# Re-ordering the top-k attention pipeline: tensor, scalar and vector schedules within a pair of query tiles

A Trainium2 kernel in raw Bass, reviewed for correctness before it was run.

## The reference

~~~python
import numpy as np
import jax
import jax.numpy as jnp
def _softmax(x, axis=-1):
    return jax.nn.softmax(x, axis=axis)
def _gelu(x):
    return jax.nn.gelu(x, approximate=True)
def _silu(x):
    return jax.nn.silu(x)
def _sigmoid(x):
    return jax.nn.sigmoid(x)
def _layernorm(x, axis=-1, eps=1e-05):
    m = jnp.mean(x, axis=axis, keepdims=True)
    v = jnp.var(x, axis=axis, keepdims=True)
    return (x - m) / jnp.sqrt(v + eps)
def _scatter_add(tgt, idx, src, axis=0):
    return tgt.at[idx].add(src)
def _segment_sum(src, seg, n):
    return jax.ops.segment_sum(src, seg, n)
kernel_name = 'mk_conv_seq_d2_conv_nchw512_r2_3fd8e4'
def setup_inputs(seed: int=0):
    np.random.seed(seed)
    _w = jnp.asarray
    def _rec_inputs():
        import jax
        import jax.numpy as jnp
        _gk = jax.random.key(seed)
        x = -0.0006537 + 1.001 * jax.random.normal(jax.random.fold_in(_gk, 1), (2, 256, 48, 48), jnp.float32)
        return x
    x = _rec_inputs()
    def _L0_conv_setup():
        import jax, jax.numpy as jnp
        import numpy as np
        HEADS = 8
        DHEAD = 32
        TOPK = 64
        EPS = 1e-05
        def _conv1x1(x, Wm, b):
            return jnp.einsum('bchw,oc->bohw', x, Wm) + b[None, :, None, None]
        def _batchnorm(y, g, b):
            m = y.mean(axis=(0, 2, 3), keepdims=True)
            v = y.var(axis=(0, 2, 3), keepdims=True)
            return (y - m) * jax.lax.rsqrt(v + EPS) * g[None, :, None, None] + b[None, :, None, None]
        def _forward(x, Wq, bq, Wk, bk, Wv, bv, Wo, bo, W1, b1, g1, be1, W2, b2, g2, be2):
            B, C, H, W = x.shape
            N = H * W
            def heads(y):
                return y.reshape(B, HEADS, DHEAD, N).transpose(0, 1, 3, 2)
            q = heads(_conv1x1(x, Wq, bq))
            k = heads(_conv1x1(x, Wk, bk))
            v = heads(_conv1x1(x, Wv, bv))
            scores = jnp.einsum('bhnd,bhmd->bhnm', q, k) * DHEAD ** (-0.5)
            kth = jax.lax.top_k(scores, TOPK)[0][..., -1:]
            masked = jnp.where(scores >= kth, scores, jnp.finfo(scores.dtype).min)
            attn = jax.nn.softmax(masked, axis=-1)
            o = jnp.einsum('bhnm,bhmd->bhnd', attn, v)
            o = o.transpose(0, 1, 3, 2).reshape(B, C, H, W)
            o = _conv1x1(o, Wo, bo) + x
            h1 = jax.nn.relu(_batchnorm(_conv1x1(o, W1, b1), g1, be1))
            h2 = _batchnorm(_conv1x1(h1, W2, b2), g2, be2)
            return h2 + o
        key = jax.random.key(seed)
        ks = jax.random.split(key, 20)
        B, C, H, W = (2, 256, 48, 48)
        MLP = 1024
        def w(k, shape, fan_in):
            return (jax.random.normal(k, shape, jnp.float32) / np.sqrt(fan_in)).astype(jnp.float32)
        x = jax.random.normal(ks[0], (B, C, H, W), jnp.float32)
        return {'x': x, 'Wq': w(ks[1], (C, C), C), 'bq': jnp.zeros((C,), jnp.float32), 'Wk': w(ks[2], (C, C), C), 'bk': jnp.zeros((C,), jnp.float32), 'Wv': w(ks[3], (C, C), C), 'bv': jnp.zeros((C,), jnp.float32), 'Wo': w(ks[4], (C, C), C), 'bo': jnp.zeros((C,), jnp.float32), 'W1': w(ks[5], (MLP, C), C), 'b1': jnp.zeros((MLP,), jnp.float32), 'g1': jnp.ones((MLP,), jnp.float32), 'be1': jnp.zeros((MLP,), jnp.float32), 'W2': w(ks[6], (C, MLP), MLP), 'b2': jnp.zeros((C,), jnp.float32), 'g2': jnp.ones((C,), jnp.float32), 'be2': jnp.zeros((C,), jnp.float32)}
    _L0_conv_all = _L0_conv_setup()
    _L0_conv_in = {k: v for k, v in _L0_conv_all.items() if k in ('Wq', 'bq', 'Wk', 'bk', 'Wv', 'bv', 'Wo', 'bo', 'W1', 'b1', 'g1', 'be1', 'W2', 'b2', 'g2', 'be2')}
    del _L0_conv_all
    def _L1_conv_setup():
        import jax, jax.numpy as jnp
        import numpy as np
        HEADS = 8
        DIM_HEAD = 32
        key = jax.random.key(seed)
        k1, k2, k3 = jax.random.split(key, 3)
        dim = 256
        hidden = HEADS * DIM_HEAD
        x = jax.random.normal(k1, (2, dim, 48, 48), dtype=jnp.float32)
        g = jnp.ones((1, dim, 1, 1), dtype=jnp.float32)
        w_qkv = jax.random.normal(k2, (hidden * 3, dim), dtype=jnp.float32) * dim ** (-0.5)
        w_out = jax.random.normal(k3, (dim, hidden), dtype=jnp.float32) * hidden ** (-0.5)
        b_out = jnp.zeros((dim,), dtype=jnp.float32)
        return {'x': x, 'g': g, 'w_qkv': w_qkv, 'w_out': w_out, 'b_out': b_out}
    _L1_conv_all = _L1_conv_setup()
    _L1_conv_in = {k: v for k, v in _L1_conv_all.items() if k in ('g', 'w_qkv', 'w_out', 'b_out')}
    del _L1_conv_all
    return {'x': x, 'L0_conv_Wq': _L0_conv_in['Wq'], 'L0_conv_bq': _L0_conv_in['bq'], 'L0_conv_Wk': _L0_conv_in['Wk'], 'L0_conv_bk': _L0_conv_in['bk'], 'L0_conv_Wv': _L0_conv_in['Wv'], 'L0_conv_bv': _L0_conv_in['bv'], 'L0_conv_Wo': _L0_conv_in['Wo'], 'L0_conv_bo': _L0_conv_in['bo'], 'L0_conv_W1': _L0_conv_in['W1'], 'L0_conv_b1': _L0_conv_in['b1'], 'L0_conv_g1': _L0_conv_in['g1'], 'L0_conv_be1': _L0_conv_in['be1'], 'L0_conv_W2': _L0_conv_in['W2'], 'L0_conv_b2': _L0_conv_in['b2'], 'L0_conv_g2': _L0_conv_in['g2'], 'L0_conv_be2': _L0_conv_in['be2'], 'L1_conv_g': _L1_conv_in['g'], 'L1_conv_w_qkv': _L1_conv_in['w_qkv'], 'L1_conv_w_out': _L1_conv_in['w_out'], 'L1_conv_b_out': _L1_conv_in['b_out']}
def reference(x, L0_conv_Wq, L0_conv_bq, L0_conv_Wk, L0_conv_bk, L0_conv_Wv, L0_conv_bv, L0_conv_Wo, L0_conv_bo, L0_conv_W1, L0_conv_b1, L0_conv_g1, L0_conv_be1, L0_conv_W2, L0_conv_b2, L0_conv_g2, L0_conv_be2, L1_conv_g, L1_conv_w_qkv, L1_conv_w_out, L1_conv_b_out):
    import jax
    import jax.numpy as jnp
    def _L0_conv_ref(x, Wq, bq, Wk, bk, Wv, bv, Wo, bo, W1, b1, g1, be1, W2, b2, g2, be2):
        import jax, jax.numpy as jnp
        import numpy as np
        HEADS = 8
        DHEAD = 32
        TOPK = 64
        EPS = 1e-05
        def _conv1x1(x, Wm, b):
            return jnp.einsum('bchw,oc->bohw', x, Wm) + b[None, :, None, None]
        def _batchnorm(y, g, b):
            m = y.mean(axis=(0, 2, 3), keepdims=True)
            v = y.var(axis=(0, 2, 3), keepdims=True)
            return (y - m) * jax.lax.rsqrt(v + EPS) * g[None, :, None, None] + b[None, :, None, None]
        def _forward(x, Wq, bq, Wk, bk, Wv, bv, Wo, bo, W1, b1, g1, be1, W2, b2, g2, be2):
            B, C, H, W = x.shape
            N = H * W
            def heads(y):
                return y.reshape(B, HEADS, DHEAD, N).transpose(0, 1, 3, 2)
            q = heads(_conv1x1(x, Wq, bq))
            k = heads(_conv1x1(x, Wk, bk))
            v = heads(_conv1x1(x, Wv, bv))
            scores = jnp.einsum('bhnd,bhmd->bhnm', q, k) * DHEAD ** (-0.5)
            kth = jax.lax.top_k(scores, TOPK)[0][..., -1:]
            masked = jnp.where(scores >= kth, scores, jnp.finfo(scores.dtype).min)
            attn = jax.nn.softmax(masked, axis=-1)
            o = jnp.einsum('bhnm,bhmd->bhnd', attn, v)
            o = o.transpose(0, 1, 3, 2).reshape(B, C, H, W)
            o = _conv1x1(o, Wo, bo) + x
            h1 = jax.nn.relu(_batchnorm(_conv1x1(o, W1, b1), g1, be1))
            h2 = _batchnorm(_conv1x1(h1, W2, b2), g2, be2)
            return h2 + o
        return _forward(x, Wq, bq, Wk, bk, Wv, bv, Wo, bo, W1, b1, g1, be1, W2, b2, g2, be2)
    def _L1_conv_ref(x, g, w_qkv, w_out, b_out):
        import jax, jax.numpy as jnp
        import numpy as np
        HEADS = 8
        DIM_HEAD = 32
        b, c, H, W = x.shape
        N = H * W
        scale = DIM_HEAD ** (-0.5)
        l2 = jnp.sqrt(jnp.sum(x * x, axis=1, keepdims=True))
        xn = x / jnp.maximum(l2, 1e-12) * g * float(c) ** 0.5
        qkv = jnp.einsum('oc,bchw->bohw', w_qkv, xn)
        q, k, v = jnp.split(qkv, 3, axis=1)
        rs = lambda t: t.reshape(b, HEADS, DIM_HEAD, N)
        q, k, v = (rs(q) * scale, rs(k), rs(v))
        sim = jnp.einsum('bhdi,bhdj->bhij', q, k)
        attn = jax.nn.softmax(sim, axis=-1)
        out = jnp.einsum('bhij,bhdj->bhdi', attn, v)
        out = out.reshape(b, HEADS * DIM_HEAD, H, W)
        return jnp.einsum('oc,bchw->bohw', w_out, out) + b_out[None, :, None, None] + x
    def _gn(v, G=32, eps=1e-05):
        B_, C_, H_, W_ = v.shape
        g = v.reshape(B_, G, C_ // G, H_, W_)
        m = jnp.mean(g, axis=(2, 3, 4), keepdims=True)
        s = jnp.var(g, axis=(2, 3, 4), keepdims=True)
        return ((g - m) / jnp.sqrt(s + eps)).reshape(v.shape)
    def _ln_c(v, eps=1e-06):
        m = jnp.mean(v, axis=1, keepdims=True)
        s = jnp.var(v, axis=1, keepdims=True)
        return (v - m) / jnp.sqrt(s + eps)
    def _ln_t(v, eps=1e-05):
        m = jnp.mean(v, axis=-1, keepdims=True)
        s = jnp.var(v, axis=-1, keepdims=True)
        return (v - m) / jnp.sqrt(s + eps)
    def _to_tokens(v):
        B_, C_, H_, W_ = v.shape
        return v.reshape(B_, C_, H_ * W_).transpose(0, 2, 1)
    def _from_tokens(t, like):
        B_, C_, H_, W_ = like.shape
        return t.transpose(0, 2, 1).reshape(B_, C_, H_, W_)
    x = _L0_conv_ref(x, L0_conv_Wq, L0_conv_bq, L0_conv_Wk, L0_conv_bk, L0_conv_Wv, L0_conv_bv, L0_conv_Wo, L0_conv_bo, L0_conv_W1, L0_conv_b1, L0_conv_g1, L0_conv_be1, L0_conv_W2, L0_conv_b2, L0_conv_g2, L0_conv_be2)
    x = _L1_conv_ref(x, L1_conv_g, L1_conv_w_qkv, L1_conv_w_out, L1_conv_b_out)
    return x
_drawn_inputs = setup_inputs
def setup_inputs(seed=0):
    import zlib
    import numpy as np
    out = dict(_drawn_inputs(seed))
    spreads = {'L0_conv_bq': (0.0, 0.1),
     'L0_conv_bk': (0.0, 0.1),
     'L0_conv_bv': (0.0, 0.1),
     'L0_conv_bo': (0.0, 0.1),
     'L0_conv_b1': (0.0, 0.1),
     'L0_conv_g1': (1.0, 0.2),
     'L0_conv_be1': (0.0, 0.1),
     'L0_conv_b2': (0.0, 0.1),
     'L0_conv_g2': (1.0, 0.2),
     'L0_conv_be2': (0.0, 0.1),
     'L1_conv_g': (1.0, 0.2),
     'L1_conv_b_out': (0.0, 0.1)}
    factors = {}
    for name, (base, spread) in spreads.items():
        noise = np.random.default_rng([zlib.crc32(name.encode()), seed]).standard_normal(out[name].shape)
        drawn = base * np.exp(spread * noise) if base else spread * noise
        out[name] = jnp.asarray(drawn.astype(out[name].dtype))
    for name, factor in factors.items():
        out[name] = (out[name] * factor).astype(out[name].dtype)
    return out
~~~

## The kernel before

This version passed the check below.

Parts that the change does not touch are left out, as marked.

~~~python
from contextlib import ExitStack
import numpy as np
import concourse.bass as bass
from concourse import mybir
F32 = mybir.dt.float32
F32R = mybir.dt.float32r
I32 = mybir.dt.int32
ALU = mybir.AluOpType
ACT = mybir.ActivationFunctionType
AX = mybir.AxisListType
P = 128
B, C, N = 2, 256, 48 * 48
KC = C // P
HEADS, D = 8, 32
MLP = 1024
MT = MLP // P
TOPK = 64
BN_EPS = 1e-5
SCALE = float(D) ** -0.5
BANK = 512
PAIR = 2 * P
PAIRS = N // PAIR
MCH = N // P
ALL_PAIRS = B * HEADS * PAIRS
CHUNK = 36
CHUNKS = N // CHUNK
KEEP = 3
REST = 8
ROUNDS = TOPK // 8
LOWEST = -3.0e38
STEEP = 2.0 ** 60
SCOLS = [(c, min(BANK, N - c)) for c in range(0, N, BANK)]
TGROUPS = [(m, min(4, MCH - m)) for m in range(0, MCH, 4)]
NTG = len(TGROUPS)
def cols(start, n):
    return slice(start, start + n) if isinstance(start, int) else bass.ds(start, n)
class Tally:
# ... lines 38 to 41 left out
def constants(nc, ctx):
    sb = lambda name, shape, dt=F32: ctx.enter_context(nc.sbuf_tensor(name, shape, dt))
# ... lines 44 to 48 left out
    made = ctx.enter_context(nc.semaphore("constants_made"))
    Tally.semaphore = ctx.enter_context(nc.semaphore("waits_alone"))
# ... lines 51 to 66 left out
def project_heads(nc, xs, w_q, w_k, w_v, q_parts, k_parts, v_all, x=None, biases=None):
    CW = BANK
    NCH = B * N // CW
    ctx = ExitStack()
    with ctx:
        layer = "p0_" if biases else "p1_"
        sb = lambda name, shape, dt=F32: ctx.enter_context(nc.sbuf_tensor(layer + name, shape, dt))
        sem = lambda name: ctx.enter_context(nc.semaphore(layer + name))
        SLOTS = 4
# ... lines 76 to 78 left out
        ps = [ctx.enter_context(nc.psum_tensor(f"{layer}ps{n}", [P, BANK], F32)) for n in range(SLOTS)]
        ps_v = [ctx.enter_context(nc.psum_tensor(f"{layer}ps_v{n}", [P, C], F32)) for n in range(2)]
# ... lines 81 to 132 left out
        def _(act):
            if biases:
                act.wait_ge(bias_loaded, 48)
            for n, (c, t, oc) in enumerate(pieces):
# ... lines 137 to 139 left out
                if biases:
                    act.activation(high[n % SLOTS][:, :], ps[n % SLOTS][:, :], ACT.Identity,
                                   bias=bias[:, t, oc:oc + 1]).then_inc(high_ready, 1)
                else:
# ... lines 144 to 162 left out
HEAD_TILES = B * MCH
AHEAD_Q = 3
# ... lines 165 to 173 left out
def attention_top(nc, cst, q_parts, k_parts, v_all, o_all):
    ctx = ExitStack()
    with ctx:
        sb = lambda name, shape, dt=F32: ctx.enter_context(nc.sbuf_tensor("a_" + name, shape, dt))
        sem = lambda name: ctx.enter_context(nc.semaphore("a_" + name))
# ... lines 179 to 193 left out
        sums = sb("sums", [P, 2])
        one_by_sum = [sb(f"one_by_sum{n}", [P, 2]) for n in range(2)]
        parts = sb("parts", [P, PAIR])
        ps_s = ctx.enter_context(nc.psum_tensor("a_ps_s", [P, 5 * BANK], F32))
        ps_t = [ctx.enter_context(nc.psum_tensor(f"a_ps_t{n}", [P, BANK], F32)) for n in range(2)]
        ps_o = ctx.enter_context(nc.psum_tensor("a_ps_o", [P, BANK], F32))
        O_COL, FLAG_COL = PAIR, PAIR + 2 * D
        k_loaded, v_ready = [sem(f"k_loaded{b}") for b in range(B)], sem("v_ready")
        q_loaded = [sem(f"q_loaded{n}") for n in range(AHEAD_Q)]
        buffers_set = sem("buffers_set")
        scores_done, scores_kept = sem("scores_done"), sem("scores_kept")
        tops_taken, dve_order = sem("tops_taken"), sem("dve_order")
        beyond_ready, beyond_counted, any_ready = sem("beyond_ready"), sem("beyond_counted"), sem("any_ready")
        kth_ready = sem("kth_ready")
        penalty_ready, masked_ready, probs_ready = sem("penalty_ready"), sem("masked_ready"), sem("probs_ready")
        turned, turned_kept = sem("turned"), sem("turned_kept")
        weighed, parts_ready, added, o_kept = sem("weighed"), sem("parts_ready"), sem("added"), sem("o_kept")
        inverse_ready = sem("inverse_ready")
        HEAD_PAIRS = B * PAIRS
        block = ctx.enter_context(nc.Block())
        @block.sync
        def _(sync):
# ... lines 216 to 220 left out
            def per_head(h, h_next):
                for pair in range(HEAD_PAIRS):
                    sync.wait_ge(scores_done, h * HEAD_TILES + 2 * pair + 2)
                    then = pair + AHEAD_Q
                    load_query_parts(sync, q_ring, q_parts, h if then < HEAD_PAIRS else h_next,
                                     then % HEAD_PAIRS, q_loaded)
                    if pair % PAIRS == PAIRS - 1:
                        b = pair // PAIRS
                        load_key_parts(sync, k_stack, k_parts, h_next, b, k_loaded[b])
            with sync.Fori(0, HEADS - 1) as h:
                per_head(h, h + 1)
            per_head(HEADS - 1, HEADS - 1)
            for n in range(AHEAD_Q):
                sync.wait_ge(q_loaded[n], 32 * (HEADS * HEAD_PAIRS // AHEAD_Q + 1))
            for b in range(B):
                sync.wait_ge(k_loaded[b], 64 * (HEADS + 1))
        @block.tensor
        def _(pe):
            pe.sem_inc(parts_ready, 1)
            pe.sem_inc(o_kept, 1)
            def score(s, h, tile, first=False):
                ahead, s = divmod(s, HEAD_TILES)
                b, pair = s // MCH, s // 2
                if s % 2 == 0:
                    pe.wait_ge(q_loaded[pair % AHEAD_Q],
                               (h + ahead) * (32 * HEAD_PAIRS // AHEAD_Q) + 32 * (pair // AHEAD_Q + 1))
                if s % MCH == 0:
                    pe.wait_ge(k_loaded[b], (h + ahead) * 64 + 64)
                if not first:
                    pe.wait_ge(scores_kept, tile)
                for c, n in SCOLS:
                    last = pe.matmul(ps_s[:, c:c + n], q_ring[pair % AHEAD_Q][:, P * (s % 2):P * (s % 2) + P],
                                     k_stack[b][:, c:c + n], start=True, stop=True)
                last.then_inc(scores_done, 1)
            def turn(s, g):
                m0, n = TGROUPS[g]
                for m in range(n):
                    last = pe.transpose(ps_t[(NTG * s + g) % 2][:, P * m:P * m + P],
                                        probs[s % 2][:, P * (m0 + m):P * (m0 + m) + P], cst["ident"][:, :])
                last.then_inc(turned, 1)
            def weigh(s, g, tile):
                pe.wait_ge(turned_kept, tile * NTG + g + 1)
                m0, n = TGROUPS[g]
                for m in range(m0, m0 + n):
                    rows = slice(D * (m % 4), D * (m % 4) + D)
                    last = pe.matmul(ps_o[rows, P * (s % 2):P * (s % 2) + P], v_s[s // MCH][:, m, :], probs_t[:, m, :],
                                     start=m < 4, stop=m + 4 >= MCH)
                if g == NTG - 1:
                    last.then_inc(weighed, 1)
            def count_beyond(pair):
                pe.wait_ge(beyond_ready, pair + 1)
                for u in range(2):
                    last = pe.matmul(ps_o[0:1, FLAG_COL:FLAG_COL + 1], beyond[:, u:u + 1], cst["ones"][:, 0:1],
                                     start=u == 0, stop=u == 1)
                last.then_inc(beyond_counted, 1)
            def add_quadrants(pair):
                pe.wait_ge(parts_ready, pair + 2)
                pe.wait_ge(o_kept, pair + 1)
                for u in range(2):
                    last = pe.matmul(ps_o[:, O_COL + D * u:O_COL + D * u + D], parts[:, P * u:P * u + P],
                                     cst["add_up"][:, :], start=True, stop=True)
                last.then_inc(added, 1)
            score(0, 0, 0, first=True)
            for s in range(1, 5):
                score(s, 0, s)
            count_beyond(0)
            with pe.Fori(0, HEADS) as h:
                for p in range(HEAD_PAIRS):
                    pair, tile, s = h * HEAD_PAIRS + p, h * HEAD_TILES + 2 * p, 2 * p
                    pe.wait_ge(probs_ready, tile + 1)
                    turn(s, 0)
                    turn(s, 1)
                    score(s + 5, h, tile + 5)
                    if p % PAIRS == 0:
                        pe.wait_ge(v_ready, h * B + p // PAIRS + 1)
                    pe.wait_ge(parts_ready, pair + 1)
                    for g in range(NTG):
                        weigh(s, g, tile)
                        if g + 2 < NTG:
                            turn(s, g + 2)
                        if g == 3:
                            score(s + 6, h, tile + 6)
                            pe.wait_ge(probs_ready, tile + 2)
                            turn(s + 1, 0)
                    turn(s + 1, 1)
                    for g in range(NTG):
                        weigh(s + 1, g, tile + 1)
                        if g + 2 < NTG:
                            turn(s + 1, g + 2)
                    add_quadrants(pair)
                    count_beyond(pair + 1)
        @block.scalar
        def _(act):
            def keep_scores(s, tile):
                act.wait_ge(scores_done, tile + 1)
                act.activation(scores_all[:, s % 4, :], ps_s[:, 0:N], ACT.Copy).then_inc(scores_kept, 1)
            def exponentials(s, tile, parity):
                act.wait_ge(masked_ready, tile + 1)
                act.activation(probs[s % 2][:, :], probs[s % 2][:, :], ACT.Exp, scale=SCALE,
                               bias=minus_max[parity][:, s % 2:s % 2 + 1], accum_out=sums[:, s % 2:s % 2 + 1]
                               ).then_inc(probs_ready, 1)
            def keep_turned(s, g, tile):
                m0, n = TGROUPS[g]
                act.wait_ge(turned, tile * NTG + g + 1)
                act.activation(probs_t[:, m0:m0 + n, :],
                               ps_t[(NTG * s + g) % 2][:, 0:n * P].rearrange("p (m q) -> p m q", q=P),
                               ACT.Copy).then_inc(turned_kept, 1)
            def penalty(u, parity):
                act.activation(probs[u][:, :], scores_all[:, 2 * parity + u, :], ACT.Relu, scale=-STEEP,
                               bias=steep_kth[parity][:, u:u + 1]).then_inc(penalty_ready, 1)
            def keep_any(pair):
                act.wait_ge(beyond_counted, pair + 1)
                act.activation(any_missed[:, :].bitcast(F32), ps_o[0:1, FLAG_COL:FLAG_COL + 1],
                               ACT.Copy).then_inc(any_ready, 1)
            for s in range(4):
                keep_scores(s, s)
            keep_any(0)
            act.wait_ge(kth_ready, 1)
            for u in range(2):
                penalty(u, 0)
            with act.Fori(0, HEADS) as h:
                for p in range(HEAD_PAIRS):
                    pair, tile, s, parity = h * HEAD_PAIRS + p, h * HEAD_TILES + 2 * p, 2 * p, p % 2
                    exponentials(s, tile, parity)
                    keep_scores(s + 4, tile + 4)
                    keep_turned(s, 0, tile)
                    keep_turned(s, 1, tile)
                    exponentials(s + 1, tile + 1, parity)
                    keep_turned(s, 2, tile)
                    keep_scores(s + 5, tile + 5)
                    for g in range(3, NTG):
                        keep_turned(s, g, tile)
                    for g in range(NTG):
                        keep_turned(s + 1, g, tile + 1)
                    act.wait_ge(weighed, tile + MCH + 3)
                    act.activation(parts[:, :], ps_o[:, 0:PAIR], ACT.Copy).then_inc(parts_ready, 1)
                    keep_any(pair + 1)
                    act.wait_ge(inverse_ready, pair + 1)
                    act.wait_ge(added, pair + 1)
                    for u in range(2):
                        last = act.activation(o_all[:, s + u, cols(h * D, D)], ps_o[:, O_COL + D * u:O_COL + D * u + D],
                                              ACT.Identity, scale=one_by_sum[parity][:, u:u + 1])
                    last.then_inc(o_kept, 1)
                    act.wait_ge(kth_ready, pair + 2)
                    for u in range(2):
                        penalty(u, 1 - parity)
        @block.gpsimd
        def _(pool):
            pool.sem_inc(weighed, MCH + 1)
            with pool.Fori(0, HEADS) as h:
                for p in range(HEAD_PAIRS):
                    tile = h * HEAD_TILES + 2 * p
                    if p % PAIRS == 0:
                        b = p // PAIRS
                        wait_alone(pool, weighed, h * HEAD_TILES + b * MCH + 1)
                        pool.tensor_copy(v_s[b][:, :, :],
                                         v_all[:, b * MCH:b * MCH + MCH, cols(h * D, D)]).then_inc(v_ready, 1)
                    for u in range(2):
                        pool.wait_ge(penalty_ready, tile + u + 1)
                        pool.tensor_tensor(probs[u][:, :], scores_all[:, 2 * (p % 2) + u, :], probs[u][:, :],
                                           ALU.subtract).then_inc(masked_ready, 1)
        @block.vector
        def _(dve):
            at = {"n": 0}
            def counted(instruction):
                at["n"] += 1
                instruction.then_inc(dve_order, 1)
                return at["n"]
            after = lambda n: dve.wait_ge(dve_order, n)
            def chunk_tops(tile, s, between=lambda c: None):
                wait_alone(dve, scores_kept, tile + 1)
                for c in range(CHUNKS):
                    last = dve.max(top8[:, s % 2, c, :], scores_all[:, s % 4, CHUNK * c:CHUNK * c + CHUNK])
                    if c < CHUNKS - 1:
                        between(c)
                last.then_inc(tops_taken, 1)
            def select(pair):
                at["n"] = 0
                wait_alone(dve, tops_taken, 2 * pair + 2)
# ... lines 400 to 425 left out
            def mark_beyond(c):
# ... lines 427 to 429 left out
                if c == 3:
                    after(at["n"])
                    dve.tensor_tensor(beyond[:, :], beyond[:, :], best[:, :, TOPK - 1],
                                      ALU.is_gt).then_inc(beyond_ready, 1)
            def hand_on(pair, parity):
                dve.sem_clear(dve_order)
                wait_alone(dve, any_ready, pair + 1)
                doubtful = dve.value_load(any_missed[0:1, 0:1], min_val=0, max_val=0x44000000)
                with dve.If(doubtful > 0):
                    for u in range(2):
                        dve.tensor_scalar(scratch[:, :], scores_all[:, 2 * parity + u, :],
                                          best[:, u, TOPK - 1:TOPK], None, ALU.is_gt, ALU.add,
                                          accum_out=above[:, u:u + 1])
                        dve.drain()
                    dve.tensor_scalar(above[:, :], above[:, :], TOPK - 0.5, None, ALU.is_gt)
                    for stage in range(4):
                        dve.drain()
                        any_of(above[:, :], stage)
                    dve.drain()
                    again = dve.value_load(any_above[0:1, 0:1], min_val=0, max_val=1)
                    with dve.If(again > 0):
                        with dve.Fori(0, 2) as u:
                            dve.tensor_copy(scratch[:, :], scores_all[:, cols(u + 2 * parity, 1), :])
                            with dve.Fori(0, ROUNDS) as r:
                                dve.drain()
                                dve.max(eight[:, :], scratch[:, :])
                                dve.drain()
                                dve.tensor_copy(best[:, cols(u, 1), cols(r * 8, 8)], eight[:, :])
                                dve.match_replace(scratch[:, :], eight[:, :], scratch[:, :], LOWEST)
                            dve.drain()
                    dve.drain()
                dve.tensor_scalar(steep_kth[parity][:, :], best[:, :, TOPK - 1], STEEP, None, ALU.mult)
                dve.tensor_scalar(minus_max[parity][:, :], best[:, :, 0], -SCALE, None,
                                  ALU.mult).then_inc(kth_ready, 1)
            def invert_sums(tile, pair, parity):
                wait_alone(dve, probs_ready, tile + 2)
                dve.reciprocal(one_by_sum[parity][:, :], sums[:, :]).then_inc(inverse_ready, 1)
            dve.memset(flag[:, :], 0.0)
            dve.memset(top8[:, :, CHUNKS:CHUNKS + REST, 1:KEEP], LOWEST).then_inc(buffers_set, 1)
            dve.wait_ge(buffers_set, 1)
            def pair_step(pair, tile, p, first=False, last=False):
                chunk_tops(tile + 1, 2 * p + 1)
                select(pair)
                after(at["n"])
                def between(c):
                    mark_beyond(c)
                    if c == 40 and not first:
                        invert_sums(tile - 2, pair - 1, (p - 1) % 2)
                if last:
                    for c in (1, 3, 40):
                        between(c)
                else:
                    chunk_tops(tile + 2, 2 * p + 2, between)
                hand_on(pair, p % 2)
            chunk_tops(0, 0)
            pair_step(0, 0, 0, first=True)
            with dve.Fori(0, HEADS - 1) as h:
                for p in range(1, HEAD_PAIRS + 1):
                    pair_step(h * HEAD_PAIRS + p, h * HEAD_TILES + 2 * p, p)
            for p in range(1, HEAD_PAIRS):
                pair_step((HEADS - 1) * HEAD_PAIRS + p, (HEADS - 1) * HEAD_TILES + 2 * p, p,
                          last=p == HEAD_PAIRS - 1)
            invert_sums(HEADS * HEAD_TILES - 2, ALL_PAIRS - 1, 1)
            dve.sem_inc(beyond_ready, 1)
            dve.sem_inc(kth_ready, 1)
def project_out(nc, cst, xs, o_all, x, w_o, b_o):
    CW = BANK
    NCH = B * N // CW
    ctx = ExitStack()
    with ctx:
        sb = lambda name, shape, dt=F32: ctx.enter_context(nc.sbuf_tensor("r_" + name, shape, dt))
        sem = lambda name: ctx.enter_context(nc.semaphore("r_" + name))
        w, bias = sb("w", [P, KC, C]), sb("bias", [P, KC])
        a = [sb(f"a{n}", [P, KC, CW]) for n in range(2)]
        ps_t = [ctx.enter_context(nc.psum_tensor(f"r_ps_t{n}", [P, CW], F32)) for n in range(4)]
        ps = [ctx.enter_context(nc.psum_tensor(f"r_ps{n}", [P, CW], F32)) for n in range(4)]
        w_loaded, x_loaded = sem("w_loaded"), [sem(f"x_loaded{b}") for b in range(B)]
        turned, a_ready, proj_done, added = sem("turned"), sem("a_ready"), sem("proj_done"), sem("added")
        xf = xs[:, :, :, :].rearrange("p k b n -> p k (b n)")
        block = ctx.enter_context(nc.Block())
        @block.sync
        def _(sync):
            sync.dma_start(w[:, :, :], w_o.rearrange("(k p) o -> p k o", p=P)).then_inc(w_loaded, 16)
            sync.dma_start(bias[:, :], b_o).then_inc(w_loaded, 16)
            for b in range(B):
                for kc in range(KC):
                    sync.dma_start(xs[:, kc, b, :], x[b, kc * P:kc * P + P, :]).then_inc(x_loaded[b], 16)
        @block.tensor
        def _(pe):
            def turn(c):
                for kc in range(KC):
                    n = KC * c + kc
                    if n >= 4:
                        pe.wait_ge(a_ready, n - 3)
                    for m in range(4):
                        last = pe.transpose(ps_t[n % 4][:, P * m:P * m + P],
                                            o_all[:, 4 * c + m, P * kc:P * kc + P], cst["ident"][:, :])
                    last.then_inc(turned, 1)
            turn(0)
            pe.wait_ge(w_loaded, 32)
            for c in range(NCH):
                if c + 1 < NCH:
                    turn(c + 1)
                pe.wait_ge(a_ready, KC * c + KC)
                for oc in range(KC):
                    n = KC * c + oc
                    if n >= 4:
                        pe.wait_ge(added, n - 3)
                    for kc in range(KC):
                        last = pe.matmul(ps[n % 4][:, :], w[:, kc, P * oc:P * oc + P], a[c % 2][:, kc, :],
# ... lines 540 to 551 left out
        def _(dve):
            dve.wait_ge(w_loaded, 32)
            dve.wait_ge(x_loaded[0], 16 * KC)
            for c in range(NCH):
                if c * CW + CW > N and c * CW <= N:
                    dve.wait_ge(x_loaded[1], 16 * KC)
                for oc in range(KC):
# ... lines 559 to 561 left out
                    dve.scalar_tensor_tensor(x_c, ps[n % 4][:, :], bias[:, oc:oc + 1], x_c,
                                             ALU.add, ALU.add).then_inc(added, 1)
def mlp(nc, cst, xs, x1, w_1, b_1, g_1, be_1, w_2, b_2, g_2, be_2, g_rms):
    CW = BANK
    NCH = B * N // CW
    ctx = ExitStack()
    with ctx:
        sb = lambda name, shape, dt=F32: ctx.enter_context(nc.sbuf_tensor("m_" + name, shape, dt))
        sem = lambda name: ctx.enter_context(nc.semaphore("m_" + name))
# ... lines 571 to 580 left out
        ps_o = ctx.enter_context(nc.psum_tensor("m_ps_o", [P, KC, BANK], F32))
        ps_h = [ctx.enter_context(nc.psum_tensor(f"m_ps_h{n}", [P, BANK], F32)) for n in range(4)]
# ... lines 583 to 607 left out
        def _(pe):
            def hidden(c):
                for mt in range(MT):
                    pe.wait_ge(hid_kept, c * MT + mt + 1)
                    for kc in range(KC):
                        last = pe.matmul(ps_h[mt % 4][:, :], w1_s[:, kc, P * mt:P * mt + P],
                                         xf[:, kc, cols(c * CW, CW)], start=kc == 0, stop=kc == KC - 1)
                    last.then_inc(hid_done, 1)
            pe.wait_ge(w1_loaded, 16)
# ... lines 617 to 619 left out
            with pe.Fori(0, NCH) as c:
                for oc in range(KC):
                    pe.wait_ge(y_kept, c * KC + oc + 1)
                    for mt in range(MT):
                        if oc == 0:
                            pe.wait_ge(relu_done, c * MT + mt + 1)
                        last = pe.matmul(ps_o[:, oc, :], w2_s[:, mt, P * oc:P * oc + P], hid[:, c, mt, :],
                                         start=mt == 0, stop=mt == MT - 1)
                    last.then_inc(y_done, 1)
# ... lines 629 to 636 left out
        def _(act):
# ... lines 638 to 641 left out
            with act.Fori(0, NCH) as c:
                for mt in range(MT):
                    act.wait_ge(hid_done, c * MT + mt + 1)
                    act.activation(hid[:, c, mt, :], ps_h[mt % 4][:, :], ACT.Identity,
                                   bias=vec["b_1"][:, mt:mt + 1]).then_inc(hid_kept, 1)
            act.wait_ge(var1_ready, 1)
            act.activation(mean1[:, :, 1], mean1[:, :, 1], ACT.Sqrt).then_inc(dev1_ready, 1)
            act.wait_ge(bn1_ready, 1)
            def relu(c):
                for mt in range(MT):
                    act.activation(hid[:, c, mt, :], hid[:, c, mt, :], ACT.Relu, scale=scale1[:, mt:mt + 1],
                                   bias=shift1[:, mt:mt + 1]).then_inc(relu_done, 1)
            def keep_y(c):
                for oc in range(KC):
                    act.wait_ge(y_done, c * KC + KC)
                    act.activation(hid[:, c, oc, :], ps_o[:, oc, :], ACT.Identity,
                                   bias=vec["b_2"][:, oc:oc + 1]).then_inc(y_kept, 1)
            relu(0)
# ... lines 660 to 666 left out
            with act.Fori(0, NCH) as c:
                for kc in range(KC):
                    last = act.activation(hid[:, c, kc, :], hid[:, c, kc, :], ACT.Identity,
                                          scale=scale2[:, kc:kc + 1], bias=shift2[:, kc:kc + 1])
                last.then_inc(y_scaled, 1)
# ... lines 672 to 678 left out
        def _(dve):
            def hidden_stats(c):
# ... lines 681 to 683 left out
                return last
            def batchnorm(blocks, stats, mean, gamma, beta, scale, shift, var_ready, dev_ready, ready, order):
                for m in range(blocks):
                    last = dve.bn_aggr(mean[:, m, :], stats[:, m, :])
# ... lines 688 to 690 left out
                dve.wait_ge(dev_ready, 1)
                dve.reciprocal(scale[:, :], mean[:, :, 1]).then_inc(bn_order, 1)
                dve.wait_ge(bn_order, order + 2)
                dve.tensor_tensor(scale[:, :], scale[:, :], gamma[:, :], ALU.mult).then_inc(bn_order, 1)
                dve.wait_ge(bn_order, order + 3)
                dve.tensor_tensor(shift[:, :], mean[:, :, 0], scale[:, :], ALU.mult).then_inc(bn_order, 1)
                dve.wait_ge(bn_order, order + 4)
                dve.tensor_tensor(shift[:, :], beta[:, :], shift[:, :], ALU.subtract).then_inc(ready, 1)
# ... lines 699 to 705 left out
            with dve.Fori(0, NCH) as c:
                for oc in range(KC):
                    dve.wait_ge(y_kept, c * KC + oc + 1 + KC)
                    dve.bn_stats(stats2[:, oc, cols(c * 6, 6)], hid[:, c, oc, :]).then_inc(xn_order, 1)
            dve.wait_ge(xn_order, NCH * KC)
            batchnorm(KC, stats2, mean2, vec["g_2"], vec["be_2"], scale2, shift2, var2_ready, dev2_ready,
# ... lines 712 to 731 left out
def attention_full(nc, cst, q_parts, k_parts, v_all, o_all):
    ctx = ExitStack()
    with ctx:
        sb = lambda name, shape, dt=F32: ctx.enter_context(nc.sbuf_tensor("b_" + name, shape, dt))
        sem = lambda name: ctx.enter_context(nc.semaphore("b_" + name))
# ... lines 737 to 745 left out
        ps_s = ctx.enter_context(nc.psum_tensor("b_ps_s", [P, 5 * BANK], F32))
        ps_t = [ctx.enter_context(nc.psum_tensor(f"b_ps_t{n}", [P, BANK], F32)) for n in range(2)]
        ps_o = ctx.enter_context(nc.psum_tensor("b_ps_o", [P, BANK], F32))
# ... lines 749 to 754 left out
        BY_DVE, BY_ACT = 2, NTG - 2
        block = ctx.enter_context(nc.Block())
        @block.sync
        def _(sync):
# ... lines 759 to 763 left out
            def per_head(h, h_next):
                for pair in range(2 * PAIRS):
                    sync.wait_ge(scores_done, h * HEAD_TILES + 2 * pair + 2)
                    then = pair + AHEAD_Q
                    load_query_parts(sync, q_ring, q_parts, h if then < 2 * PAIRS else h_next,
# ... lines 769 to 775 left out
            for n in range(AHEAD_Q):
                sync.wait_ge(q_loaded[n], 32 * (HEADS * 2 * PAIRS // AHEAD_Q + 1))
            for b in range(B):
                sync.wait_ge(k_loaded[b], 64 * (HEADS + 1))
        @block.gpsimd
        def _(pool):
            pool.sem_inc(weighed, MCH + 1)
            with pool.Fori(0, HEADS) as h:
                for b in range(B):
                    wait_alone(pool, weighed, h * HEAD_TILES + b * MCH + 1)
                    pool.tensor_copy(v_s[b][:, :, :],
                                     v_all[:, b * MCH:b * MCH + MCH, cols(h * D, D)]).then_inc(v_ready, 1)
        @block.tensor
        def _(pe):
            pe.sem_inc(kept_by_act, BY_ACT)
            pe.sem_inc(o_ready, 1)
            def score(s, h, tile, first=False):
                ahead, s = divmod(s, HEAD_TILES)
                b, pair = s // MCH, s // 2
# ... lines 795 to 804 left out
                last.then_inc(scores_done, 1)
            def turn(s, g, tile):
                if g < BY_DVE:
                    pe.wait_ge(kept_by_act, tile * BY_ACT + g + BY_ACT - 1)
# ... lines 809 to 816 left out
                last.then_inc(turned, 1)
            def weigh(s, g, tile):
                if g < BY_DVE:
                    pe.wait_ge(kept_by_dve, tile * BY_DVE + g + 1)
# ... lines 821 to 828 left out
            def add_quadrants(tile):
                pe.wait_ge(parts_ready, tile + 1)
                pe.matmul(ps_o[:, P:P + D], parts[:, :], cst["add_up"][:, :], start=True, stop=True).then_inc(added, 1)
            score(0, 0, 0, first=True)
            score(1, 0, 1)
            with pe.Fori(0, HEADS) as h:
                for s in range(HEAD_TILES):
# ... lines 836 to 842 left out
                    if s % MCH == 0:
                        pe.wait_ge(v_ready, h * B + s // MCH + 1)
                    pe.wait_ge(o_ready, tile + 1)
                    for g in range(NTG):
# ... lines 847 to 852 left out
        def _(act):
# ... lines 854 to 858 left out
            with act.Fori(0, HEADS) as h:
                for s in range(HEAD_TILES):
                    tile = h * HEAD_TILES + s
                    exponentials(s + 1, tile + 1)
                    for g in range(BY_DVE, NTG):
                        m0, n = TGROUPS[g]
                        act.wait_ge(turned, tile * NTG + g + 1)
                        act.activation(soft_t[:, m0:m0 + n, :],
                                       ps_t[(NTG * s + g) % 2][:, 0:n * P].rearrange("p (m q) -> p m q", q=P),
                                       ACT.Copy).then_inc(kept_by_act, 1)
                    act.wait_ge(weighed, tile + MCH + 2)
                    act.activation(parts[:, :], ps_o[:, 0:P], ACT.Copy).then_inc(parts_ready, 1)
        @block.vector
        def _(dve):
            def shift(s, tile):
                dve.wait_ge(scores_done, tile + 1)
                dve.tensor_scalar(soft[s % 3][:, :], ps_s[:, 0:N], -SCALE, None, ALU.mult, ALU.min,
                                  accum_out=minus_max[s % 3][:, 0:1]).then_inc(shifted_ready, 1)
            def finish(s, h, tile):
                dve.wait_ge(added, tile + 1)
                dve.wait_ge(inverse_ready, tile + 1)
                dve.tensor_scalar(o_all[:, s, cols(h * D, D)], ps_o[:, P:P + D], one_by_sum[s % 2][:, 0:1], None,
                                  ALU.mult).then_inc(o_ready, 1)
            shift(0, 0)
            shift(1, 1)
            with dve.Fori(0, HEADS) as h:
                for s in range(HEAD_TILES):
                    tile = h * HEAD_TILES + s
                    for g in range(BY_DVE):
                        m0, n = TGROUPS[g]
                        dve.wait_ge(turned, tile * NTG + g + 1)
                        dve.tensor_copy(soft_t[:, m0:m0 + n, :],
                                        ps_t[(NTG * s + g) % 2][:, 0:n * P].rearrange("p (m q) -> p m q", q=P)
                                        ).then_inc(kept_by_dve, 1)
                    dve.wait_ge(soft_ready, tile + 1)
                    dve.reciprocal(one_by_sum[s % 2][:, :], sums[s % 2][:, :]).then_inc(inverse_ready, 1)
                    if s:
                        finish(s - 1, h, tile - 1)
                    shift(s + 2, tile + 2)
                finish(HEAD_TILES - 1, h, h * HEAD_TILES + HEAD_TILES - 1)
def output(nc, cst, o_all, x1, w_out, b_out, out):
    CW = BANK
    NCH = B * N // CW
    ctx = ExitStack()
    with ctx:
        sb = lambda name, shape, dt=F32: ctx.enter_context(nc.sbuf_tensor("o_" + name, shape, dt))
        sem = lambda name: ctx.enter_context(nc.semaphore("o_" + name))
        w, bias = sb("w", [P, KC, C]), sb("bias", [P, KC])
        a, y = [sb(f"a{n}", [P, KC, CW]) for n in range(2)], sb("y", [P, KC, B * N])
        ps_t = [ctx.enter_context(nc.psum_tensor(f"o_ps_t{n}", [P, CW], F32)) for n in range(4)]
        ps = [ctx.enter_context(nc.psum_tensor(f"o_ps{n}", [P, CW], F32)) for n in range(4)]
# ... lines 910 to 914 left out
        def _(sync):
# ... lines 916 to 919 left out
            for c in range(NCH):
                for oc in range(KC):
                    sync.wait_ge(added, KC * c + oc + 1)
                    col = c * CW
                    while col < c * CW + CW:
# ... lines 925 to 931 left out
        def _(pe):
            pe.wait_ge(w_loaded, 32)
            def turn(c):
                for kc in range(KC):
                    n = KC * c + kc
# ... lines 937 to 943 left out
            for c in range(NCH):
# ... lines 945 to 947 left out
                for oc in range(KC):
                    n = KC * c + oc
                    if n >= 4:
                        pe.wait_ge(added, n - 3)
                    for kc in range(KC):
                        last = pe.matmul(ps[n % 4][:, :], w[:, kc, P * oc:P * oc + P], a[c % 2][:, kc, :],
# ... lines 954 to 965 left out
        def _(dve):
            dve.wait_ge(w_loaded, 32)
            dve.wait_ge(x_loaded, 16 * KC)
            for c in range(NCH):
                for oc in range(KC):
# ... lines 971 to 973 left out
                    dve.scalar_tensor_tensor(y_c, ps[n % 4][:, :], bias[:, oc:oc + 1], y_c,
                                             ALU.add, ALU.add).then_inc(added, 1)
def build(nc, t, out):
    x1 = nc.dram_tensor("x1", [C, B * N], F32).ap()
    q_parts = nc.dram_tensor("q_parts", [2, C, B * N], F32).ap()
    k_parts = nc.dram_tensor("k_parts", [2, C, B * N], F32).ap()
    ctx = ExitStack()
    with ctx:
        cst = constants(nc, ctx)
        xs = ctx.enter_context(nc.sbuf_tensor("xs", [P, KC, B, N], F32))
        v_top = xs[:, :, :, :].rearrange("p k b n -> p (k b n)").rearrange("p (m c) -> p m c", c=C)
        with nc.sbuf_tensor("x_in", [P, KC, B, N], F32) as x_in:
            project_heads(nc, x_in, t["w_q0"], t["w_k0"], t["w_v0"], q_parts, k_parts, v_top, t["x"],
                          (t["b_q"], t["b_k"], t["b_v"]))
        with nc.sbuf_tensor("o_top", [P, B * MCH, C], F32) as o_top:
# ... lines 989 to 992 left out
        o_all = ctx.enter_context(nc.sbuf_tensor("o_all", [P, B * MCH, C], F32))
        with nc.sbuf_tensor("v_all", [P, B * MCH, C], F32) as v_all:
# ... lines 995 to 999 left out
def kernel(**inputs):
# ... lines 1001 to 1021 left out
    t = {name: nc.dram_tensor(name, v.shape, F32, kind="ExternalInput").ap() for name, v in arrays.items()}
    out = nc.dram_tensor("out", [B, C, N], F32, kind="ExternalOutput").ap()
# ... lines 1024 to 1027 left out
~~~

## The change

The change rebalances `attention_top` so that the next pair's masking starts sooner. The tensor engine runs the same turn, score and weigh sequence for both tiles of a pair and counts the `beyond` flags between them. The scalar engine can then take the flag early, build `penalty(0)` before the second tile's transposes are kept, and build `penalty(1)` before `finish`. The vector engine inverts the sums later, at chunk 60, and its closing increments move ahead of the last inversion so that the final pair can drain.

~~~diff
--- before.py
+++ after.py
@@ -285,31 +285,26 @@
                 score(s, 0, s)
             count_beyond(0)
             with pe.Fori(0, HEADS) as h:
                 for p in range(HEAD_PAIRS):
-                    pair, tile, s = h * HEAD_PAIRS + p, h * HEAD_TILES + 2 * p, 2 * p
-                    pe.wait_ge(probs_ready, tile + 1)
-                    turn(s, 0)
-                    turn(s, 1)
-                    score(s + 5, h, tile + 5)
-                    if p % PAIRS == 0:
-                        pe.wait_ge(v_ready, h * B + p // PAIRS + 1)
-                    pe.wait_ge(parts_ready, pair + 1)
-                    for g in range(NTG):
-                        weigh(s, g, tile)
-                        if g + 2 < NTG:
-                            turn(s, g + 2)
-                        if g == 3:
-                            score(s + 6, h, tile + 6)
-                            pe.wait_ge(probs_ready, tile + 2)
-                            turn(s + 1, 0)
-                    turn(s + 1, 1)
-                    for g in range(NTG):
-                        weigh(s + 1, g, tile + 1)
-                        if g + 2 < NTG:
-                            turn(s + 1, g + 2)
+                    pair, tile = h * HEAD_PAIRS + p, h * HEAD_TILES + 2 * p
+                    for u in range(2):
+                        s = 2 * p + u
+                        pe.wait_ge(probs_ready, tile + u + 1)
+                        turn(s, 0)
+                        turn(s, 1)
+                        score(s + 5, h, tile + u + 5)
+                        if u == 0:
+                            if p % PAIRS == 0:
+                                pe.wait_ge(v_ready, h * B + p // PAIRS + 1)
+                            pe.wait_ge(parts_ready, pair + 1)
+                        for g in range(NTG):
+                            weigh(s, g, tile + u)
+                            if g + 2 < NTG:
+                                turn(s, g + 2)
+                        if u == 0:
+                            count_beyond(pair + 1)
                     add_quadrants(pair)
-                    count_beyond(pair + 1)
         @block.scalar
         def _(act):
             def keep_scores(s, tile):
                 act.wait_ge(scores_done, tile + 1)
@@ -331,8 +326,15 @@
             def keep_any(pair):
                 act.wait_ge(beyond_counted, pair + 1)
                 act.activation(any_missed[:, :].bitcast(F32), ps_o[0:1, FLAG_COL:FLAG_COL + 1],
                                ACT.Copy).then_inc(any_ready, 1)
+            def finish(s, h, pair, parity):
+                act.wait_ge(inverse_ready, pair + 1)
+                act.wait_ge(added, pair + 1)
+                for u in range(2):
+                    last = act.activation(o_all[:, s + u, cols(h * D, D)], ps_o[:, O_COL + D * u:O_COL + D * u + D],
+                                          ACT.Identity, scale=one_by_sum[parity][:, u:u + 1])
+                last.then_inc(o_kept, 1)
             for s in range(4):
                 keep_scores(s, s)
             keep_any(0)
             act.wait_ge(kth_ready, 1)
@@ -342,29 +344,21 @@
                 for p in range(HEAD_PAIRS):
                     pair, tile, s, parity = h * HEAD_PAIRS + p, h * HEAD_TILES + 2 * p, 2 * p, p % 2
                     exponentials(s, tile, parity)
                     keep_scores(s + 4, tile + 4)
-                    keep_turned(s, 0, tile)
-                    keep_turned(s, 1, tile)
+                    for g in range(NTG):
+                        keep_turned(s, g, tile)
+                    keep_any(pair + 1)
                     exponentials(s + 1, tile + 1, parity)
-                    keep_turned(s, 2, tile)
                     keep_scores(s + 5, tile + 5)
-                    for g in range(3, NTG):
-                        keep_turned(s, g, tile)
+                    act.wait_ge(kth_ready, pair + 2)
+                    penalty(0, 1 - parity)
                     for g in range(NTG):
                         keep_turned(s + 1, g, tile + 1)
                     act.wait_ge(weighed, tile + MCH + 3)
                     act.activation(parts[:, :], ps_o[:, 0:PAIR], ACT.Copy).then_inc(parts_ready, 1)
-                    keep_any(pair + 1)
-                    act.wait_ge(inverse_ready, pair + 1)
-                    act.wait_ge(added, pair + 1)
-                    for u in range(2):
-                        last = act.activation(o_all[:, s + u, cols(h * D, D)], ps_o[:, O_COL + D * u:O_COL + D * u + D],
-                                              ACT.Identity, scale=one_by_sum[parity][:, u:u + 1])
-                    last.then_inc(o_kept, 1)
-                    act.wait_ge(kth_ready, pair + 2)
-                    for u in range(2):
-                        penalty(u, 1 - parity)
+                    penalty(1, 1 - parity)
+                    finish(s, h, pair, parity)
         @block.gpsimd
         def _(pool):
             pool.sem_inc(weighed, MCH + 1)
             with pool.Fori(0, HEADS) as h:
@@ -472,12 +466,12 @@
                 select(pair)
                 after(at["n"])
                 def between(c):
                     mark_beyond(c)
-                    if c == 40 and not first:
+                    if c == 60 and not first:
                         invert_sums(tile - 2, pair - 1, (p - 1) % 2)
                 if last:
-                    for c in (1, 3, 40):
+                    for c in (1, 3, 60):
                         between(c)
                 else:
                     chunk_tops(tile + 2, 2 * p + 2, between)
                 hand_on(pair, p % 2)
@@ -488,11 +482,11 @@
                     pair_step(h * HEAD_PAIRS + p, h * HEAD_TILES + 2 * p, p)
             for p in range(1, HEAD_PAIRS):
                 pair_step((HEADS - 1) * HEAD_PAIRS + p, (HEADS - 1) * HEAD_TILES + 2 * p, p,
                           last=p == HEAD_PAIRS - 1)
-            invert_sums(HEADS * HEAD_TILES - 2, ALL_PAIRS - 1, 1)
             dve.sem_inc(beyond_ready, 1)
             dve.sem_inc(kth_ready, 1)
+            invert_sums(HEADS * HEAD_TILES - 2, ALL_PAIRS - 1, 1)
 def project_out(nc, cst, xs, o_all, x, w_o, b_o):
     CW = BANK
     NCH = B * N // CW
     ctx = ExitStack()
~~~

## The check

The check is the build for the chip, then a run in the instruction-level simulator with its race detector on. The run must end, and the outputs must be finite and agree with the reference within bounds. The ways it can end:

A. it passes
B. a data race: two accesses to the same memory (SBUF, PSUM or DRAM) that nothing orders, a PSUM bank conflict among them
C. a semaphore race: a wait that different increments can meet, or an increment or clear that is not ordered with a wait and can change what the wait sees
D. deadlock or hang: instructions wait on each other for ever, whether the build finds the cycle, the simulator stops, or the run times out
E. NaN or inf turns up in an output or on the way
F. wrong values: finite, but they differ from the reference by more than the check allows
G. a read of memory that was never written or still holds another tile's data, or an access out of bounds
H. the build refuses the kernel: no space, an operand or instruction that the hardware rules do not allow, or a check of the builder such as low-precision accumulation
I. the chip stops the program with an error

## The review, before the run

**`ps_o`, one bank, PE writes against ACT reads.** `count_beyond(pair + 1)` now sits between the two tiles' weighings.
- Tile s's four quadrant groups are already stopped. The `start` on row 0 clears bits only, and tile s+1 restarts each quadrant with `start=m < 4`.
- ACT's `keep_any(pair + 1)` precedes `exponentials(s + 1, ...)`. PE waits `probs_ready, tile + u + 1` before touching the bank again, so that read is ordered.
- `add_quadrants` waits `parts_ready, pair + 2` and `o_kept, pair + 1`. The next pair's `weigh` waits on `turned_kept`, which ACT raises after `finish`. Safe.

**`probs`.** `penalty(0, 1 - parity)` follows all five `keep_turned(s, g, tile)`, so every transpose of `probs[0]` has completed. `penalty(1, ...)` likewise follows `keep_turned(s + 1, ...)`. Safe.

**`probs_t` and `ps_t`.** `turn(s + 1, 0)` now follows `weigh(s, 4)`. That `weigh` waited for `turned_kept` at tile·5+5. Bank parity 5s+g still alternates. Safe.

**`scores_all`.** `keep_scores(s + 4)` and `(s + 5)` each follow the exponentials that waited for GpSimd's subtraction on that slot. The DVE's use of the slot ended before the earlier `kth_ready`. Safe.

**`sums`, `one_by_sum`, `parts`.** `finish` still waits `inverse_ready` and `added` before the next exponentials and the next `parts` copy. Safe.

**Deadlock.**
- `exponentials(s + 1)` now depends on `beyond_ready` q+2. That comes from `mark_beyond` at c=3, before the c=60 inversion waits for `probs_ready`.
- c=60 exists, since CHUNKS is 64 and `between` runs for c<63.
- The DVE needs `scores_kept` tile+5, which ACT raises before `keep_turned`.
- At pair 143, PE needs `beyond_ready` 145 before the last exponential. The closing `sem_inc` calls therefore had to precede the last `invert_sums`. No cycle remains.

**Counts.** Scores made: 5+288=293. Scores kept: 4+288=292. Penalties: 2+288=290 against 288 used. `parts_ready` and `o_kept` keep their initial 1. `weighed` is 19+tile+2 at the wait for tile+21. All agree.

**`kth_ready` at the tail: the least trusted place.** The 144th increment is attached to the last `hand_on`: `dve.tensor_scalar(minus_max[parity]...).then_inc(kth_ready, 1)`. It fires when that instruction completes. The DVE now follows it at once with `dve.sem_inc(beyond_ready, 1)` and `dve.sem_inc(kth_ready, 1)`.

The Trainium skill's page "PSUM — Partial Sum Buffer" says that semaphore operations run on the sequencer, which waits only for earlier instructions to be dispatched, not completed.

In trip 142 ACT executes `act.wait_ge(kth_ready, pair + 2)`, which is 144. With the count at 143, either the `tensor_scalar` or the bare `sem_inc` can bring it to 144. If the bare one comes first, `penalty(0, ...)` may read `steep_kth[1]`, and later `minus_max[1]`, before they are written.

Before the change, `invert_sums` stood in between and waited for `probs_ready` 288. ACT reaches that count only after its wait for 144, so the extra increment was ordered.

The neighbouring `sem_inc(beyond_ready, 1)` is still safe. `hand_on` waits `any_ready` 144, which follows PE's wait for `beyond_ready` 144.

The open question is whether the detector treats a bare increment as ordered behind an engine instruction on the same queue. This code waits on `dve_order` and `tops_taken` inside one engine, which suggests that issue and completion are separated.

**Shapes, dtypes, numerics.** Operands and arithmetic are unchanged. The surplus last penalties read initialised buffers, and GpSimd does not consume them.

Chances: A 37%, B 7%, C 47%, D 4%, E 1%, F 2%, G 1%, H 1%, I 0%.

Forecast: C.

## The result

The version failed with a semaphore race.

~~~text
SemaphoreRace: Activation (I-4912) waits for semaphore $129 a_kth_ready >= 144, which can be met by DVE (I-15993) (incremented it to 144) and also by DVE (I-15995) (incremented it to 145): on hardware the wait may pass after either.
~~~

## The repair

A later version passed the same check. Against the failing version:

~~~diff
--- before.py
+++ after.py
@@ -478,18 +478,19 @@
             chunk_tops(0, 0)
             pair_step(0, 0, 0, first=True)
             with dve.Fori(0, HEADS - 1) as h:
                 for p in range(1, HEAD_PAIRS + 1):
                     pair_step(h * HEAD_PAIRS + p, h * HEAD_TILES + 2 * p, p)
             for p in range(1, HEAD_PAIRS):
                 pair_step((HEADS - 1) * HEAD_PAIRS + p, (HEADS - 1) * HEAD_TILES + 2 * p, p,
                           last=p == HEAD_PAIRS - 1)
             dve.sem_inc(beyond_ready, 1)
+            dve.wait_ge(penalty_ready, 2 * ALL_PAIRS)
             dve.sem_inc(kth_ready, 1)
             invert_sums(HEADS * HEAD_TILES - 2, ALL_PAIRS - 1, 1)
 def project_out(nc, cst, xs, o_all, x, w_o, b_o):
     CW = BANK
     NCH = B * N // CW
     ctx = ExitStack()
     with ctx:
         sb = lambda name, shape, dt=F32: ctx.enter_context(nc.sbuf_tensor("r_" + name, shape, dt))
         sem = lambda name: ctx.enter_context(nc.semaphore("r_" + name))
~~~

## Why

**The fault.** The change moved the last `invert_sums(HEADS * HEAD_TILES - 2, ALL_PAIRS - 1, 1)` behind `dve.sem_inc(beyond_ready, 1)` and `dve.sem_inc(kth_ready, 1)`. Nothing then kept the bare increment of `kth_ready` away from a wait that was meant for the increment before it.

**The count.** `ALL_PAIRS` is 2·8·9 = 144. Each `hand_on` raises `kth_ready` once, on the `tensor_scalar` that writes `minus_max[parity]`, so pairs 0 to 143 give 1 to 144. The bare `sem_inc` gives 145. The scalar engine waits for 1 before its loop and for `pair + 2` inside it, which is 2 to 145. The wait in the message, `a_kth_ready >= 144`, is therefore the one in trip 142. The two increments named are that of the last `hand_on` and the closing `sem_inc`.

**Why the other waits are clean.** `hand_on(pair, ...)` waits for `any_ready, pair + 1`. The scalar engine raises that value in `keep_any` of trip `pair - 1`, after its `kth_ready` wait of trip `pair - 2`. So increment 144 cannot come before the wait for 143 has passed.

The closing `sem_inc` has no such guard. The vector engine's last waits on the scalar engine before it are for `probs_ready` 286, in the c = 60 inversion of `pair_step` 143, and for `any_ready` 144. In trip 142 both are raised before `act.wait_ge(kth_ready, pair + 2)`. The wait for 144 may still be pending when the second increment arrives.

**Before the change** `invert_sums` stood in between and waited for `probs_ready` 288. The scalar engine reaches 288 in trip 143, behind the wait for 144. That ordered the two increments apart.

**The repair.** It adds one line, `dve.wait_ge(penalty_ready, 2 * ALL_PAIRS)`, in front of the `kth_ready` increment. Two penalties precede the loop and each trip adds two. After trips 0 to 142 the count is 2 + 286 = 288, and the last of these is `penalty(1, 1 - parity)` of trip 142. It follows the wait for 144 on the same engine. The bare increment can now come only after that wait has passed, and only the `tensor_scalar` can pass it.

The new wait is itself unambiguous. Penalty 289 belongs to trip 143 and stands behind the wait for 145, which needs this increment. The line cures the fault; the order now exists in the program. The repair has no other changed line.

**What could stay.** `dve.sem_inc(beyond_ready, 1)` needs no guard. `hand_on` of pair 143 waits for `any_ready` 144, which follows the tensor engine's wait for `beyond_ready` 144. It also had to move forward. In trip 143 `keep_any(144)` now stands before `exponentials(s + 1, ...)`, so `probs_ready` 288 depends on `beyond_ready` 145.

The `kth_ready` increment did not have to move. In trip 143 the wait for 145 comes after the exponential that makes `probs_ready` 288. Leaving that one increment behind `invert_sums` should also work (not run).

**Not settled.** The message does not show whether the checker regards the two vector-engine increments as unordered with each other, or objects only that the wait is not ordered before the second. The repair answers both.

## On a chip

It could do harm: the Trainium skill's page "PSUM — Partial Sum Buffer" says semaphore operations run on the sequencer, which waits only for earlier instructions to be dispatched. The bare increment could then supply 144 before the `tensor_scalar` completes, and `penalty(0, 1 - parity)` of trip 142 could read `steep_kth[1]` still holding pair 141's threshold, giving wrong masks in the last pair. This rests on that page, the code and the tool's words about hardware; no chip run is shown.

## The review in hindsight

The review forecast C and named the semaphore, the value 144, the trip and both increments that the message reports. The deciding step was to ask what had separated the two increments before the change: "`invert_sums` stood in between and waited for `probs_ready` 288."

It also cleared the neighbouring `sem_inc(beyond_ready, 1)` by a chain through `any_ready` 144. The repair leaves that line unguarded, and it passed.

One step was wrong: "The closing `sem_inc` calls therefore had to precede the last `invert_sums`." That holds for `beyond_ready` only. In trip 143 `exponentials(s + 1, tile + 1, parity)` stands before `act.wait_ge(kth_ready, pair + 2)`, so `probs_ready` 288 does not depend on `kth_ready` 145. Reading the two closing lines separately would have shown that one of the two moves was not needed to avoid the deadlock.

The 37% left on A rested on how the detector treats a bare increment. The loop gives no precedent for A: every increment in `hand_on` is held back by `any_ready` until the previous `kth_ready` wait has passed, and the closing one alone has nothing of the kind.

## What to carry to other kernels

When increments at the tail of a kernel move forward past a wait, check whether that wait was what kept them apart from the increments before them. For each bare increment to n+1 that follows an engine instruction's increment to n, find the line which proves that the wait for n has already passed or that the engine instruction has completed. A bare semaphore increment runs on the sequencer and, with no drain or wait between that covers the engine instruction before it, is no proof that this instruction has completed. Judge each moved increment alone: one may have to move to avoid a deadlock while its neighbour need not.
